# A change to a kernel

A Trainium2 kernel in raw Bass. Each change is traced through the code before it is run; then its result is given, and at the end why.

## The inputs

From the reference program:

~~~python
kernel_name = 'mk_perceiver_d2_seqx_r4_64f019'
~~~

The reference program's inputs, by name, type and shape:

~~~text
x: float32 [16, 64, 256]
ctx_1024: float32 [16, 256, 256]
mask_BxS2_ik0: int32 [16, 256]
L0_xattn_ln_l_w: float32 [256]
L0_xattn_ln_l_b: float32 [256]
L0_xattn_ln_c_w: float32 [256]
L0_xattn_ln_c_b: float32 [256]
L0_xattn_Wq: float32 [256, 1024]
L0_xattn_Wkv: float32 [256, 2048]
L0_xattn_Wo: float32 [1024, 256]
L0_xattn_bo: float32 [256]
L0_attn_wq: float32 [256, 64]
L0_attn_bq: float32 [64]
L0_attn_wqc: float32 [64, 128]
L0_attn_bqc: float32 [128]
L0_attn_wqr: float32 [256, 128]
L0_attn_bqr: float32 [128]
L0_attn_wkv: float32 [256, 64]
L0_attn_bkv: float32 [64]
L0_attn_wkr: float32 [256, 128]
L0_attn_bkr: float32 [128]
L0_attn_wkc: float32 [64, 128]
L0_attn_bkc: float32 [128]
L0_attn_wv: float32 [64, 256]
L0_attn_bv: float32 [256]
L0_attn_wo: float32 [256, 256]
L0_attn_bo: float32 [256]
L0_ffn_ln1_g: float32 [256]
L0_ffn_ln1_b: float32 [256]
L0_ffn_ln2_g: float32 [256]
L0_ffn_ln2_b: float32 [256]
L0_ffn_Wq: float32 [256, 256]
L0_ffn_Wk: float32 [256, 256]
L0_ffn_Wv: float32 [256, 256]
L0_ffn_Wo: float32 [256, 256]
L0_ffn_Wg: float32 [256, 8]
L0_ffn_W1: float32 [8, 256, 1024]
L0_ffn_b1: float32 [8, 1024]
L0_ffn_W2: float32 [8, 1024, 256]
L0_ffn_b2: float32 [8, 256]
L1_xattn_Wq: float32 [256, 256]
L1_xattn_bq: float32 [256]
L1_xattn_Wk: float32 [256, 256]
L1_xattn_bk: float32 [256]
L1_xattn_Wv: float32 [256, 256]
L1_xattn_bv: float32 [256]
L1_xattn_Wo: float32 [256, 256]
L1_xattn_bo: float32 [256]
L1_attn_W_Q: float32 [256, 256]
L1_attn_W_K: float32 [256, 256]
L1_attn_W_V: float32 [256, 256]
L1_attn_W_O: float32 [256, 256]
L1_ffn_k0: bool [512, 1024]
L1_ffn_k1: bool [1024, 1024]
L1_ffn_k2: bool [1024, 256]
L1_ffn_s0: float32 []
L1_ffn_s1: float32 []
L1_ffn_s2: float32 []
~~~

## The kernel

This version passes the check below. Parts that the changes do not touch are left out, as marked.

~~~python
from contextlib import ExitStack
import numpy as np
import concourse.bass as bass
from concourse import mybir
F32 = mybir.dt.float32
F32R = mybir.dt.float32r
BF16 = mybir.dt.bfloat16
U8 = mybir.dt.uint8
U32 = mybir.dt.uint32
I32 = mybir.dt.int32
ALU = mybir.AluOpType
ACT = mybir.ActivationFunctionType
AX_X = mybir.AxisListType.X
P = 128
B, N, D, S = 16, 64, 256, 256
T = B * N // P
KD = D // P
H = 16
INNER = 1024
VW = 66
XVW = 18
E, F = 8, 1024
FT = F // P
# ... lines 24 to 32 left out
COLS = {}
# ... lines 34 to 38 left out
def build(nc, a, out):
    with ExitStack() as ctx:
        at = [(nc.sbuf_base + 31) // 32 * 32]
        def sb(name, shape, dt=F32):
            size = int(np.prod(shape[1:])) * (1 if dt == U8 else 2 if dt == BF16 else 4)
            here = at[0]
            at[0] += (size + 31) // 32 * 32
            assert at[0] <= nc.sbuf_usable_end, (name, at[0])
            return nc.alloc_sbuf_tensor_at(name, shape, dt, offset=here)
        def sem(name):
            return ctx.enter_context(nc.semaphore(name))
        ps = ctx.enter_context(nc.psum_tensor("ps", [P, 8, 512], F32))
# ... lines 51 to 54 left out
        ident = cst[:, C_IDENT:C_IDENT + P]
        identb = sb("identb", [P, P], BF16)
        causalb = sb("causalb", [P, N], BF16)
# ... lines 58 to 65 stand in the diff
        maskT = sb("maskT", [P, B, 2])
        maskTi = sb("maskTi", [P, B, 2], I32)
        padneg = sb("padneg", [P, B, S], BF16)
        head_of = cst[:, C_HEAD:C_HEAD + 8]
        par_of = cst[:, C_PAR:C_PAR + 2]
# ... lines 71 to 89 left out
        def vec(name, i=0):
            at0, _ = COLS[name]
            return col[:, at0 + i:at0 + i + 1]
        gw = sb("gw", [P, T, 4])
        tri = nc.alloc_sbuf_tensor_at("tri", [P, P], BF16, offset=at[0])
# ... lines 95 to 119 left out
        before = sb("before", [P, P], BF16)
# ... lines 121 to 124 left out
        class X0:
# ... lines 126 to 128 left out
            latT = sb("x0latT", [P, KD, P])
# ... lines 130 to 136 left out
            pT = sb("x0pT", [P, 8, 512])
# ... lines 138 to 140 left out
            attT = sb("x0attT", [P, 8, P])
# ... lines 142 to 148 left out
        at[0] = mark
        h = sb("h", [P, D])
        h1_at = at[0]
        class SB:
            hT = sb("sa_hT", [P, KD, P])
            cqkvT = sb("cqkvT", [P, P])
            rope = sb("rope", [P, 4, P])
            qbd = [sb(f"sa_qbd{i}", [P, KD, 2, 2, N]) for i in range(3)]
# ... lines 157 to 164 stand in the diff
            attT = sb("sa_attT", [P, KD, P])
# ... lines 166 to 172 stand in the diff
        yg_at = mark1 + 4 * KD * F
        ew1 = [sb(f"ew{i}_1", [P, KD, F]) for i in range(NW)]
        ew2_at = at[0]
        ew2 = [sb(f"ew{i}_2", [P, FT, D]) for i in range(NW2)]
# ... lines 177 to 191 left out
        end_moe, at[0] = at[0], h1_at
# ... lines 193 to 197 left out
        at[0] = w_mla_at
# ... lines 199 to 201 left out
        at[0] = w_sq_at + 8 * D
# ... lines 203 to 205 left out
        at[0] = end_moe
        maskrow = nc.alloc_sbuf_tensor_at("maskrow", [P, B // 2, S], I32, offset=u_at)
        at[0] = mark1
# ... lines 209 to 228 left out
        at[0] = mark2
# ... lines 230 to 237 left out
        ld = {k: sem("ld_" + k) for k in ("x", "rest", "const", "x0q", "x0k", "x0v", "x0o", "mla", "sq0", "sq1", "xw", "pad", "wg", "b2", "zero")}
# ... lines 239 to 280 left out
        LEAD = 5
        ITEMS = [("mla", _t) for _t in range(LEAD)]
# ... lines 283 to 288 left out
        def is_mla(n):
            return 0 <= n < len(ITEMS) and ITEMS[n][0] == "mla"
        def mla_pair(n):
            return is_mla(n) and is_mla(n + 1)
        def is_ffn(n):
            return 0 <= n < len(ITEMS) and ITEMS[n][0] == "ffn"
        def routed(span, n):
            return span == 0 and n < 2 * T and is_ffn(n)
        ROWS = {(k, _t): n * T + _t for k, n in (("mla", 0), ("mlp", 5)) for _t in range(T)}
# ... lines 298 to 304 left out
        for _n in range(-2, 2 * T + 2):
# ... lines 306 to 333 left out
        def row_apply(dve, t, src, dsts, phase):
            idx, one = ROWS[phase, t], bass.ds(t, 1)
# ... lines 336 to 348 left out
            def bank(self, t, k):
                return self.banks[self.at[t, k] % len(self.banks)]
            def wait_emptied(self, eng, t, k):
                eng.wait_ge(*self.emptied[self.at[t, k]])
            def wait_filled(self, eng, t, k):
                eng.wait_ge(self.fill, self.at[t, k] + 1)
            def wait_free(self, pe, t, k):
                n = self.at[t, k] - len(self.banks)
                if n >= 0:
                    pe.wait_ge(*self.emptied[n])
        class SA:
            fill = sem("sa_fill")
            by_act = sem("sa_by_act")
            by_dve = sem("sa_by_dve")
            tri = sem("sa_tri")
            tables = sem("sa_tables")
            ready = sem("sa_ready")
            frame = sem("sa_frame")
            v_frame = sem("sa_v_frame")
            roped0 = sem("sa_roped0")
            roped = sem("sa_roped")
# ... lines 370 to 378 stand in the diff
            x_done = sem("sa_x_done")
        class C0:
            fill, by_act, by_dve = SA.fill, SA.by_act, SA.by_dve
            A_hi = sem("c0_A_hi")
            w_hi = sem("c0_w_hi")
            w_lo = sem("c0_w_lo")
# ... lines 385 to 388 left out
            exp = sem("c0_exp")
            clip = sem("c0_clip")
            pv = sem("c0_pv")
# ... lines 392 to 395 left out
        FILLS = [(("x0", 0), k) for k in ("cT0", "cT1", "K0", "K1", "lat", "K2", "K3", "q0", "q1", "A00", "A01", "A10", "A11", "v0", "v1", "A20", "A21", "A30", "A31")]
# ... lines 397 to 417 left out
        for _lo, _hi in SPANS:
            if _lo:
                FILLS += X1_FILLS
            for _n in range(_lo, _hi + (1 if _lo else 4)):
                def _at(m, *kinds):
                    return [(m, k) for k in kinds if _lo <= m < _hi]
                def _routed(m, k):
# ... lines 425 to 446 stand in the diff
        def bank_of(t, k):
            return RS.bank(("x0", t), k)
        def wait_emptied(eng, t, k):
            RS.wait_emptied(eng, ("x0", t), k)
        def wait_filled(eng, t, k):
            RS.wait_filled(eng, ("x0", t), k)
        def wait_bank(pe, t, k):
            RS.wait_free(pe, ("x0", t), k)
        S_BANK, PV_BANK = (4, 5), 6
# ... lines 456 to 558 left out
            def fill_T(t, pg):
                pe.wait_ge(C0.att, 2 * t + pg + 1)
                wait_bank(pe, t, f"T{pg}")
                dst = bank_of(t, f"T{pg}")
                for j in range(4):
                    last = nc.tensor.transpose(dst[:, j * P:j * P + P], g.att[:, 4 * pg + j, :], ident)
                last.then_inc(C0.fill, 1)
# ... lines 566 to 636 left out
            def q(t):
                wait_filled(act, t, "q0")
                nc.scalar.activation(g.qT[:, 0:4, :], bank_of(t, "q0"), ACT.Copy).then_inc(C0.by_act, 1)
# ... lines 640 to 648 left out
            def v(t, i):
                wait_filled(act, t, f"v{i}")
                nc.scalar.activation(g.v[:, i // 2, 0:8, 0:64], bank_of(t, f"v{i}").rearrange("p (h d) -> p h d", h=8), ACT.Copy).then_inc(C0.by_act, 1)
# ... lines 652 to 696 left out
        def self_tables(dve):
            nc.vector.tensor_copy(identb[:, :], ident).then_inc(setup, 1)
            nc.vector.tensor_copy(causalb[:, :], cst[:, C_CAUSAL:C_CAUSAL + N]).then_inc(setup, 1)
            nc.vector.tensor_reduce(row_is[:, :], ident.rearrange("p (r c) -> p c r", c=32)[:, 0:8, :], AX_X, ALU.add).then_inc(setup, 1)
# ... lines 701 to 704 left out
            for b in range(2):
                half = slice(64 * b, 64 * b + 64)
                nc.vector.memset(frame[half, (1 - b) * XVW:(1 - b) * XVW + XVW], 0.0)
                nc.vector.memset(frame[half, b * XVW:b * XVW + 16], 0.0)
                last = nc.vector.memset(frame[half, b * XVW + 16:b * XVW + XVW], 1.0)
# ... lines 710 to 722 stand in the diff
                xt = x[:, t, :]
# ... lines 724 to 740 left out
                nc.vector.tensor_scalar(g.cT[:, 1, :], bank_of(t, "cT1"), vec("ln_c_w", 1), vec("ln_c_b", 1), ALU.mult, ALU.add).then_inc(C0.by_dve, 1)
# ... lines 742 to 747 left out
            def q(t):
                wait_filled(dve, t, "q1")
                nc.vector.tensor_copy(g.qT[:, 4:8, :], bank_of(t, "q1")).then_inc(C0.by_dve, 1)
# ... lines 751 to 760 left out
            def v(t, i):
                wait_filled(dve, t, f"v{i}")
                nc.vector.tensor_copy(g.v[:, i // 2, 8:16, 0:64], bank_of(t, f"v{i}").rearrange("p (h d) -> p h d", h=8)).then_inc(C0.by_dve, 1)
# ... lines 764 to 773 left out
                nc.vector.tensor_copy(g.attT[:, 4:8, :], bank_of(t, "T1")).then_inc(C0.by_dve, 1)
# ... lines 775 to 868 left out
        class C1:
            fill, by_act, by_dve = SA.fill, SA.by_act, SA.by_dve
            w_hi = sem("c1_w_hi")
            w_lo = sem("c1_w_lo")
# ... lines 873 to 878 left out
            neg_hi = sem("c1_neg_hi")
            neg = sem("c1_neg")
            e_ps = sem("c1_e_ps")
            exp = sem("c1_exp")
# ... lines 883 to 885 left out
        class R1:
            def bank(t, k):
                return RS.bank(("x1", t), k)
            def wait_emptied(eng, t, k):
                RS.wait_emptied(eng, ("x1", t), k)
            def wait_filled(eng, t, k):
                RS.wait_filled(eng, ("x1", t), k)
            def wait_free(pe, t, k):
                RS.wait_free(pe, ("x1", t), k)
        Q1 = ps[:, 4:8, :]
        def pe_x1(pe):
            g = X1
            def fill_lat(t):
                pe.wait_ge(rn_done, ROW_BASE["x1"] + t + 1)
                R1.wait_free(pe, t, "lat")
                for i in range(KD):
                    last = nc.tensor.transpose(R1.bank(t, "lat")[:, i * P:i * P + P], h[:, i * P:i * P + P], ident)
                last.then_inc(C1.fill, 1)
            def fill_q(t):
                R1.wait_emptied(pe, t, "lat")
# ... lines 906 to 912 stand in the diff
                if i == 0:
                    if t == 0:
                        pe.wait_ge(C1.w_lo, 1)
# ... lines 916 to 922 left out
                last.then_inc(C1.fill, 1)
# ... lines 924 to 956 left out
            def fill_neg(t, b):
                pe.wait_ge(C1.neg, 2 * t + b + 1)
                R1.wait_free(pe, t, f"neg{b}")
                nc.tensor.transpose(R1.bank(t, f"neg{b}")[:, 0:N].bitcast(BF16), g.neg[b][:, :, :].rearrange("p r c -> p (r c)"), identb[:, :]).then_inc(C1.fill, 1)
            def exponents(t, b):
                R1.wait_emptied(pe, t, f"neg{b}")
                quad_free(t, b, True)
                for kt in range(2):
                    keys = slice(b * S + kt * P, b * S + kt * P + P)
                    for hf in range(2):
                        at0 = (2 * kt + hf) * P
# ... lines 968 to 975 left out
            def fill_pv(t, half):
# ... lines 977 to 983 left out
                for hd in range(8 * half, 8 * half + 8):
                    hf, r, par = hd // 8, hd // 2 % 4, hd % 2
                    for kt in range(2):
                        for b in range(2):
                            last = nc.tensor.matmul(R1.bank(t, "pv")[64 * b:64 * b + 64, hd * XVW:hd * XVW + XVW],
                                                    g.pT[:, b, kt, r, hf, par * N:par * N + N], g.v[t % 2][:, 2 * b + kt, hd, :],
                                                    start=(kt == 0), stop=(kt == 1), skip_group_check=True)
                if half == 1:
                    last.then_inc(C1.fill, 1)
            def fill_T(t):
                R1.wait_emptied(pe, t, "pv")
                R1.wait_free(pe, t, "T")
                for i in range(KD):
                    last = nc.tensor.transpose(R1.bank(t, "T")[:, i * P:i * P + P], g.att[:, i * P:i * P + P], ident)
                last.then_inc(C1.fill, 1)
            def fill_y(t):
# ... lines 1000 to 1006 stand in the diff
                fill_k(0, 1)
# ... lines 1008 to 1044 left out
            def k(t):
                R1.wait_filled(act, t, "k0")
                nc.scalar.activation(g.kT[t % 2][:, 0, :], R1.bank(t, "k0"), ACT.Identity, bias=vec("xbk", 0)).then_inc(C1.by_act, 1)
            def v(t):
                R1.wait_filled(act, t, "v0")
                nc.scalar.activation(g.v[t % 2][:, 0:2, :, 0:16], R1.bank(t, "v0").rearrange("p (k h d) -> p k h d", k=2, d=16), ACT.Copy).then_inc(C1.by_act, 1)
            def neg(t, b):
                R1.wait_filled(act, t, f"neg{b}")
                nc.scalar.activation(g.negT[b][:, :], R1.bank(t, f"neg{b}")[:, 0:N].bitcast(BF16), ACT.Copy).then_inc(C1.by_act, 1)
            def exps(t, b):
                act.wait_ge(C1.e_ps, 2 * t + b + 1)
                if t > 0:
                    R1.wait_filled(act, t - 1, "pv")
                for kt in range(2):
                    nc.scalar.activation(g.pT[:, b, kt, :, :, :].rearrange("p r f n -> p r (f n)"), Q1[:, :, kt * S:kt * S + S], ACT.Exp,
                                         bias=maskT[:, 2 * t + b, kt:kt + 1], scale=0.25).then_inc(C1.exp, 1)
# ... lines 1061 to 1107 left out
            def k(t):
                R1.wait_filled(dve, t, "k1")
                nc.vector.tensor_scalar(g.kT[t % 2][:, 1, :], R1.bank(t, "k1"), vec("xbk", 1), None, ALU.add).then_inc(C1.by_dve, 1)
            def v(t):
                R1.wait_filled(dve, t, "v1")
                nc.vector.tensor_copy(g.v[t % 2][:, 2:4, :, 0:16], R1.bank(t, "v1").rearrange("p (k h d) -> p k h d", k=2, d=16)).then_inc(C1.by_dve, 1)
# ... lines 1114 to 1196 left out
        def pe_self(pe, span, last):
# ... lines 1198 to 1205 left out
                    last = nc.tensor.transpose(RS.bank(n, "hT")[:, k * P:k * P + P], h[:, k * P:k * P + P], ident)
# ... lines 1207 to 1217 left out
                        last = nc.tensor.matmul(RS.bank(n, "rope")[:, i * P:i * P + P], w_mla[:, k, P + i * P:2 * P + i * P], g.hT[:, k, :],
                                                start=(k == 0), stop=(k == 1))
# ... lines 1220 to 1226 left out
            def fill_qk(n, what):
# ... lines 1228 to 1234 left out
                last.then_inc(SA.fill, 1)
            def fill_v(n):
# ... lines 1237 to 1239 left out
                else:
                    for k in range(KD):
                        last = nc.tensor.matmul(RS.bank(n, "v")[:, 0:D], g.hT[:, k, :], square(n)[:, k, 2, :], start=(k == 0), stop=(k == 1))
# ... lines 1243 to 1252 stand in the diff
                    pe.wait_ge(C0.exp, 8 * T)
                    pe.wait_ge(C0.att, 2 * T)
                if mla:
                    pe.wait_ge(SA.rope, ITEMS[n][1] + 1)
                else:
                    RS.wait_emptied(pe, n, "k")
                RS.wait_emptied(pe, n, "qkc" if mla else "q")
                causal = ITEMS[n][0] != "ffn"
                if causal:
                    for r in range(4):
                        nc.tensor.matmul(QS[:, r, 0:D], identb[:, :], causalb[:, :].rearrange("p (o n) -> p o n", o=1).broadcast_to((P, 4, N)),
# ... lines 1264 to 1301 stand in the diff
                for j in range(8):
                    r, par = divmod(j, 2)
                    for hf in range(2):
                        at_p = hf * P + par * N
                        last = nc.tensor.matmul(RS.bank(n, "pv")[64 * hf:64 * hf + 64, 2 * j * XVW:2 * j * XVW + 2 * XVW], g.pT[:, r, at_p:at_p + N],
                                                g.v[n % 3][:, 8 * hf + j, :, :].rearrange("p b d -> p (b d)"), start=True, stop=True, skip_group_check=True)
                last.then_inc(SA.fill, 1)
            def fill_T(n):
                RS.wait_emptied(pe, n, "pv")
                RS.wait_free(pe, n, "T")
                for k in range(KD):
                    last = nc.tensor.transpose(RS.bank(n, "T")[:, k * P:k * P + P], g.att[:, k * P:k * P + P], ident)
                last.then_inc(SA.fill, 1)
            def fill_y(n):
                RS.wait_emptied(pe, n, "T")
                RS.wait_free(pe, n, "y")
                for k in range(KD):
                    w = w_mlao[:, k, :] if ITEMS[n][0] == "mla" else square(n)[:, k, 3, :]
                    last = nc.tensor.matmul(RS.bank(n, "y")[:, 0:D], g.attT[:, k, :], w, start=(k == 0), stop=(k == 1))
                last.then_inc(SA.fill, 1)
# ... lines 1322 to 1327 left out
            def fill_router(n):
                RS.wait_emptied(pe, n, "mT")
                RS.wait_free(pe, n, "router")
                for k in range(KD):
                    last = nc.tensor.matmul(RS.bank(n, "router")[:, 0:E], g.mT[:, k, :], wg[:, k, 0:E], start=(k == 0), stop=(k == 1))
                last.then_inc(SA.fill, 1)
# ... lines 1334 to 1349 left out
            def keep_clock(bank, k):
                for _ in range(k):
                    nc.tensor.matmul(bank[:, 0:D], ident, w_sq[span][:, 0, 0, :], start=True, stop=True, skip_group_check=True)
# ... lines 1353 to 1377 left out
            else:
# ... lines 1379 to 1401 left out
                RS.wait_free(pe, ("x1", t), "pv")
# ... lines 1403 to 1406 left out
                x1_T(t)
                fill_qk(lo + 2, "q")
# ... lines 1409 to 1416 stand in the diff
                        scores(n + 1)
                    if n == hi - 3:
# ... lines 1419 to 1443 stand in the diff
                    if n == lo + 1:
                        fill_rope(n + 2)
                    if ahead:
# ... lines 1447 to 1452 left out
                else:
                    if ahead:
                        scores(n + 1)
                    begun = span == 1 and n == lo
                    if front and not begun:
# ... lines 1458 to 1489 stand in the diff
                    fill_hT(n + 3)
                if routed(span, n - 2):
                    fill_mT(n - 2)
                if routed(span, n - 3):
# ... lines 1494 to 1502 left out
        def act_self(act, span, last):
            lo, hi = SPANS[span]
            g = SB
            def hT(n):
# ... lines 1507 to 1517 left out
            def qkc(n):
# ... lines 1519 to 1523 left out
                nc.scalar.activation(g.kT[n % 3][:, 0, :], bank[:, P:2 * P], ACT.Gelu, bias=vec("bkc")).then_inc(SA.by_act, 1)
            def rope(n):
                act.wait_ge(SA.roped, ITEMS[n][1] + 1)
                for par in range(2):
                    nc.scalar.activation(g.qbd[n % 3][:, 1, :, par, :], g.rope[:, 0, :].rearrange("p (b n) -> p b n", b=2), ACT.Gelu, scale=par_of[:, par:par + 1])
                nc.scalar.activation(g.kT[n % 3][:, 1, :], g.rope[:, 2, :], ACT.Gelu).then_inc(SA.rope, 1)
            def q(n):
                RS.wait_filled(act, n, "q")
                for par in range(2):
# ... lines 1533 to 1551 stand in the diff
                attT_b = g.attT[:, :, :].rearrange("p k (b n) -> p k b n", b=2)
                if ITEMS[n][0] == "mla":
                    for k in range(KD):
                        last = nc.scalar.activation(attT_b[:, k, :, :], bank[:, k, :, :], ACT.Identity, bias=vec("bv0", k))
                else:
                    last = nc.scalar.activation(attT_b, bank, ACT.Copy)
                last.then_inc(SA.by_act, 1)
            def mT(n):
# ... lines 1560 to 1562 left out
                last.then_inc(SA.by_act, 1)
            if span == 0:
                act.wait_ge(SA.tables, 2)
# ... lines 1566 to 1569 left out
                rope(lo)
                hT(lo + 1)
                lat(lo + 1)
# ... lines 1573 to 1625 stand in the diff
                    mT(n - 2)
                if span == 0 and n in (2, 4):
                    expert_upper(act, 0, n // 2 - 1)
                if span == 1 and n == hi - 3:
                    ff_upper(act, 2)
                    ff_upper(act, 3)
                if span == 1 and lo + 2 <= n < lo + 6:
# ... lines 1633 to 1639 stand in the diff
            row_apply(dve, t, x[:, t, :], [h[:, :]], stage)
        def dve_self(dve, span, last):
            lo, hi = SPANS[span]
            g = SB
            def norm(n):
                stage, t = ITEMS[n]
                if n > lo:
                    RS.wait_filled(dve, n - 1, "hT")
                row_apply(dve, t, x[:, t, :], [u[:, t, :], h[:, :]] if stage == "ffn" else [h[:, :]], stage)
            def rotate(n):
                RS.wait_filled(dve, n, "rope")
                cos, sin = cst[:, C_COS:C_COS + P], cst[:, C_SIN:C_SIN + P]
                for i, (bias, tab) in enumerate((("bqr", cos), ("bqs", sin), ("bkr", cos), ("bks", sin))):
                    last = nc.vector.scalar_tensor_tensor(g.rope[:, i, :], RS.bank(n, "rope")[:, i * P:i * P + P], vec(bias), tab, ALU.add, ALU.mult)
                last.then_inc(SA.by_dve, 1)
                RS.wait_emptied(dve, n, "rope")
                nc.vector.tensor_tensor(g.rope[:, 0, :], g.rope[:, 0, :], g.rope[:, 1, :], ALU.add)
                nc.vector.tensor_tensor(g.rope[:, 2, :], g.rope[:, 2, :], g.rope[:, 3, :], ALU.add).then_inc(SA.roped, 1)
            def v(n):
                RS.wait_filled(dve, n, "v")
                dve.wait_ge(SA.v_frame, 3 * span + 3)
                for b in range(2):
# ... lines 1662 to 1679 stand in the diff
                    RS.wait_filled(dve, n - 1, "T")
                pv = RS.bank(n, "pv")[:, 0:H * XVW].rearrange("p (j b d) -> p j b d", j=8, b=2)
                rinv = g.rinv[:, :].rearrange("p (j b) -> p j b", b=2)
                nc.vector.reciprocal(rinv, pv[:, :, :, 16]).then_inc(SA.rinv, 1)
                dve.wait_ge(SA.rinv, n + 1)
                nc.vector.tensor_tensor(g.att[:, :].rearrange("p (b j d) -> p j b d", b=2, j=8), pv[:, :, :, 0:16],
                                        g.rinv[:, :].rearrange("p (j b o) -> p j b o", b=2, o=1).broadcast_to((P, 8, 2, 16)), ALU.mult).then_inc(SA.by_dve, 1)
# ... lines 1687 to 1716 left out
            else:
                dve_ff_start(dve)
# ... lines 1719 to 1737 stand in the diff
                if ahead:
# ... lines 1739 to 1741 left out
                if is_mla(n + 2):
# ... lines 1743 to 1752 stand in the diff
                        ff_norm(dve, 2 + i)
                if span == 1 and n > hi - 3:
                    f = 3 * (n - hi + 2)
                    for i in range(f + 1, min(f + 3, FT)):
                        ff_split(dve, i)
# ... lines 1758 to 1760 left out
                final = n - hi if span == 0 else None
                if final == 1:
# ... lines 1763 to 1770 stand in the diff
                    moe_norm(n - 2)
                if final == -2:
# ... lines 1773 to 1980 left out
        def expert_upper(act, b, i):
# ... lines 1982 to 1985 left out
            nc.scalar.activation(ew2_hi[b % 2][:, sl, :], ew2[b % NW2][:, sl, :], ACT.Copy).then_inc(MO.w_hi, 1)
        def expert_lower(dve, b, i):
            sl = slice(NF * i, NF * i + NF)
            dve.wait_ge(MO.w_hi, NP * b + i + 1)
            nc.vector.tensor_tensor(ew2_lo[b % NW2][:, sl, :], ew2[b % NW2][:, sl, :], ew2_hi[b % 2][:, sl, :].bitcast(F32), ALU.subtract).then_inc(MO.w_lo, 1)
# ... lines 1991 to 2000 stand in the diff
                    pe.wait_ge(MO.gate, 1)
# ... lines 2002 to 2213 left out
            xT_hi = sem("ff_xT_hi")
# ... lines 2215 to 2238 left out
        def ff_rows(pe, t):
            pe.wait_ge(rn_done, ROW_BASE["mlp"] + t + 1)
            if t < 6:
                RS.wait_free(pe, ("ff", t), "T")
            else:
                RS.wait_emptied(pe, *FILLS[last_fill[t % 2]])
            for k in range(KD):
                last = nc.tensor.transpose(ff_bank(t)[:, k * P:k * P + P], fn[t % 2][:, k * P:k * P + P], ident)
            last.then_inc(SA.fill if t < 6 else FF.xT_ps, 1)
# ... lines 2248 to 2253 left out
        def ff_upper(act, t):
            i = t % 4
            if t < 6:
                RS.wait_filled(act, ("ff", t), "T")
            else:
                act.wait_ge(FF.xT_ps, t - 5)
            nc.scalar.activation(fxT[0][:, :, i * P:i * P + P], ff_bank(t)[:, 0:D].rearrange("p (k n) -> p k n", k=2), ACT.Copy).then_inc(FF.xT_hi, 1)
# ... lines 2261 to 2368 left out
        def _(sp):
            def whole(dst, src, s):
                sp.dma_start(dst, src).then_inc(s, 16)
            def weight(name):
                return a[name].rearrange("(k p) n -> p k n", p=P)
# ... lines 2374 to 2414 left out
            with sp.Fori(0, T // 2 - 1) as i:
                for s in range(2):
                    sp.wait_ge(ln_done, 2 * (2 * i + s) + 2)
                    ctx_tile(2 * i + s + 2, s)
# ... lines 2419 to 2426 stand in the diff
            nothing = padneg.rearrange("p b s -> p (b s)").bitcast(F32)
            for i, n in enumerate((8, 8, 7)):
                whole(moe_in.rearrange("(p r) d -> p (r d)", p=P)[:, 8 * D * i:8 * D * i + n * D], nothing[:, 0:n * D], ld["zero"])
            def rows_of(b):
                sp.wait_ge(MO.xT_ps, max(b - NG, 1))
                sp.dma_start(xg[b % NG][:, :], block_rows(moe_in, b)).then_inc(ld_xg[b % NG], 16)
            def expert_in(b):
                if b < E:
                    return slice(b, b + 1)
                sp.wait_ge(MO.owner, 1)
# ... lines 2437 to 2453 left out
            for b in range(NB):
# ... lines 2455 to 2466 left out
                else:
                    store_of(b - 1)
                    if b + NW - 1 < NB:
                        first_of(b + NW - 1)
                    if b + NW2 - 1 < NB:
# ... lines 2472 to 2477 stand in the diff
            store_of(NB - 1)
            for t in range(2, T):
                sp.wait_ge(C1.cT, t - 1)
                ctx_blocks(t, t % 2)
            sp.wait_ge(C1.x_done, T)
# ... lines 2483 to 2486 left out
            for c in range(4):
                sp.wait_ge(FF.y_free, 2 * c + 4)
                sp.dma_start(out_v[:, 2 * c:2 * c + 2, :], x[:, 2 * c:2 * c + 2, :]).then_inc(stored, 16)
# ... lines 2490 to 2493 left out
        def _(pool):
# ... lines 2495 to 2508 left out
        def _(act):
# ... lines 2510 to 2514 left out
            x1 = x1_tiles()
# ... lines 2516 to 2518 left out
        def _(dve):
# ... lines 2520 to 2551 left out
    half = lambda v: np.concatenate([v[64:], v[:64]])
# ... lines 2553 to 2580 left out
~~~

## The check

Each version is built for the chip and then run in the instruction-level simulator with its race detector on. The run must end, and the outputs must be finite and agree with the reference within bounds. A version can fail by a data race, a semaphore race, a deadlock, NaN or inf, wrong values, a read of memory that it has not written, or a refusal by the build. The simulator fills memory that was never written with NaN and refuses most reads of bytes that still belong to an earlier tile.

## Change 1, to the kernel above

~~~diff
--- before.py
+++ after.py
@@ -58,8 +58,6 @@
         one_row = sb("one_row", [P, P], BF16)
         frame = sb("frame", [P, 2 * XVW])
         pick_row = sb("pick_row", [P, 2, P], BF16)
-        pick_neg = sb("pick_neg", [P, 2, P], BF16)
-        causalTb = sb("causalTb", [P, N], BF16)
         bqc_par = sb("bqc_par", [P, 2])
         exp_next = sb("exp_next", [P, 1])
         row_is = sb("row_is", [P, 8])
@@ -157,8 +155,6 @@
             kT = [sb(f"sa_kT{i}", [P, KD, P]) for i in range(3)]
             v = [sb(f"sa_v{i}", [P, H, 2, XVW]) for i in range(3)]
             max = sb("sa_max", [P, 4, 4])
-            neg = sb("sa_neg", [P, 4, 32], BF16)
-            negT = sb("sa_negT", [P, P], BF16)
             pT = sb("sa_pT", [P, 4, D])
             rinv = sb("sa_rinv", [P, H])
             att = sb("sa_att", [P, D])
@@ -166,7 +162,9 @@
             mT = sb("sa_mT", [P, KD, P])
         u_at = at[0]
         u = sb("u", [P, T, D])
-        xw = sb("xw", [P, KD, 4, D])
+        xw_at = at[0]
+        xw = sb("xw", [P, 4, KD, D])
+        sa_P = [nc.alloc_sbuf_tensor_at(f"sa_P{i}", [P, 4, D], F32, offset=xw_at + 16 * D * i) for i in range(2)]
         ffs = sb("ffs", [P, 2])
         minus1 = sb("minus1", [P, 1])
         mark1 = at[0]
@@ -370,9 +368,7 @@
             rope = sem("sa_rope")
             s_ps = sem("sa_s_ps")
             max = sem("sa_max")
-            neg_hi = sem("sa_neg_hi")
-            neg = sem("sa_neg")
-            e_ps = sem("sa_e_ps")
+            shift = sem("sa_shift")
             exp = sem("sa_exp")
             rinv = sem("sa_rinv")
             x_bias = sem("sa_x_bias")
@@ -425,22 +421,23 @@
                     return [(m, k)] if routed(_lo, m) else []
                 def _ff(kind, *which):
                     return [(("ff", t), kind) for t in which] if _lo else []
-                FILLS += _at(_n, "neg")
                 if _lo and _n >= _hi - 3:
                     if _n == _hi - 3:
-                        FILLS += _at(_n + 2, "k", "q") + _at(_n - 1, "pv") + _ff("T", 0, 1) + _at(_n + 2, "v") + _at(_n - 1, "T", "y") + _ff("T", 2, 3)
+                        FILLS += _at(_n + 2, "k", "q") + _at(_n - 1, "pv") + _at(_n, "P0", "P1") + _ff("T", 0, 1) + _at(_n - 1, "T") + _at(_n + 2, "v") + _at(_n - 1, "y") + _ff("T", 2, 3)
+                    elif _n < _hi:
+                        f = 3 * (_n - _hi + 2)
+                        FILLS += _ff("h", f, f + 1) + _at(_n - 1, "pv") + _at(_n, "P0", "P1") + _at(_n - 1, "T") + _ff("h", f + 2) + _at(_n - 1, "y")
                     else:
-                        f = 3 * (_n - _hi + 2)
-                        FILLS += _ff("h", f, f + 1) + _at(_n - 1, "pv") + _ff("h", *range(f + 2, min(f + 3, FT))) + _ff("T", 4, 5) * (_n == _hi) + _at(_n - 1, "T", "y")
+                        FILLS += _ff("h", 6) + _at(_n - 1, "pv") + _ff("h", 7) + _at(_n - 1, "T") + _ff("T", 4, 5) + _at(_n - 1, "y")
                     continue
                 FILLS += _at(_n + 2, *(("lat", "rope", "qkc") if is_mla(_n + 2) else ("k", "q") if not _lo or _n > _lo else ())) + _at(_n - 1, "pv")
                 _early = mla_pair(_n + 2)
-                FILLS += _routed(_n - 3, "router") + _at(_n + 2, "v") + _at(_n + 3, "hT") * _early + _at(_n - 1, "T", "y")
+                FILLS += _at(_n, "P0", "P1") + _at(_n - 1, "T") + _at(_n + 2, "v") + _routed(_n - 3, "router") + _at(_n + 3, "hT") * _early + _at(_n - 1, "y")
                 FILLS += _at(_n + 3, "hT") * (not _early) + _routed(_n - 2, "mT") + _routed(_n - 3, "rank")
-        _more = [(n, "v") for n, (k, _) in enumerate(ITEMS) if k == "mla"] + [(n, k) for n, k in FILLS if k[0] == "A"]
+        _more = [(n, k) for n in range(3 * T) for k in ("v", "P1")] + [(n, k) for n, k in FILLS if k[0] == "A"]
         _more += [(("ff", t), "T") for t in range(6)]
         _more += [(("x1", t), k) for t in range(T) for k in ("q", "k1")]
-        RS = Ring([ps[:, i, :] for i in range(4)], FILLS, ("cT1", "q1", "K1", "K3", "v1", "v3", "v5", "v7", "T1", "rope", "k", "pv", "y", "y2", "router", "rank"),
+        RS = Ring([ps[:, i, :] for i in range(4)], FILLS, ("cT1", "q1", "K1", "K3", "v1", "v3", "v5", "v7", "T1", "rope", "pv", "y", "y2", "router", "rank"),
                   SA.fill, SA.by_act, SA.by_dve, _more)
         QS = ps[:, 4:8, :]
         last_fill = [max(n for n in range(len(FILLS)) if n % 4 == i) for i in range(4)]
@@ -710,13 +707,7 @@
             last.then_inc(SA.frame, 1)
             route_start(dve)
             dve.wait_ge(SA.tri, 1)
-            nc.vector.tensor_scalar(bqc_par[:, :], par_of, vec("bqc"), None, ALU.mult).then_inc(SA.tables, 1)
-            for b in range(2):
-                nc.vector.tensor_copy(causalTb[64 * b:64 * b + 64, :], tri[64 * b:64 * b + 64, 64 * b:64 * b + 64])
-                for hf in range(2):
-                    one = row_is[:, 2 * b + hf:2 * b + hf + 1], row_is[:, 4 + 2 * b + hf:5 + 2 * b + hf]
-                    last = nc.vector.tensor_tensor(pick_neg[:, hf, 64 * b:64 * b + 64], one[0].broadcast_to((P, N)), one[1].broadcast_to((P, N)), ALU.add)
-            last.then_inc(SA.tables, 1)
+            nc.vector.tensor_scalar(bqc_par[:, :], par_of, vec("bqc"), None, ALU.mult).then_inc(SA.tables, 2)
         def dve_x0(dve):
             g = X0
             def norm(t, part):
@@ -906,7 +897,7 @@
                 R1.wait_free(pe, t, "q")
                 for i in range(KD):
                     for k in range(KD):
-                        last = nc.tensor.matmul(R1.bank(t, "q")[:, i * P:i * P + P], xw[:, k, 0, i * P:i * P + P], g.latT[:, k, :],
+                        last = nc.tensor.matmul(R1.bank(t, "q")[:, i * P:i * P + P], xw[:, 0, k, i * P:i * P + P], g.latT[:, k, :],
                                                 start=(k == 0), stop=(k == KD - 1))
                 last.then_inc(C1.fill, 1)
             def fill_k(t, i):
@@ -1000,7 +991,7 @@
                 R1.wait_emptied(pe, t, "T")
                 R1.wait_free(pe, t, "y")
                 for k in range(KD):
-                    last = nc.tensor.matmul(R1.bank(t, "y")[:, 0:D], g.attT[:, k, :], xw[:, k, 3, :], start=(k == 0), stop=(k == KD - 1))
+                    last = nc.tensor.matmul(R1.bank(t, "y")[:, 0:D], g.attT[:, k, :], xw[:, 3, k, :], start=(k == 0), stop=(k == KD - 1))
                 last.then_inc(C1.fill, 1)
             def tiles():
                 fill_k(0, 0)
@@ -1243,10 +1234,8 @@
                 last.then_inc(SA.fill, 1)
             def scores(n):
                 mla = ITEMS[n][0] == "mla"
-                if n > lo + 1:
-                    pe.wait_ge(SA.exp, n - 1)
-                elif n > lo:
-                    pe.wait_ge(SA.max, n)
+                if n > lo:
+                    pe.wait_ge(SA.shift, n)
                 elif n > 0:
                     pe.wait_ge(C1.exp, 4 * T)
                 else:
@@ -1264,38 +1253,22 @@
                                          start=True, stop=False, skip_group_check=True)
                 for b in range(2):
                     for hf in range(2):
-                        at0 = (2 * b + hf) * N
+                        at0 = (2 * hf + b) * N
                         for r in range(4):
                             last = nc.tensor.matmul(QS[:, r, at0:at0 + N], g.qbd[n % 3][32 * r:32 * r + 32, hf, b, :, :].rearrange("p a n -> p (a n)"),
                                                     g.kT[n % 3][32 * r:32 * r + 32, hf, b * N:b * N + N], start=not causal, stop=True, skip_group_check=True)
                 last.then_inc(SA.s_ps, 1)
-            def fill_neg(n):
-                pe.wait_ge(SA.neg, n + 1)
-                RS.wait_free(pe, n, "neg")
-                nc.tensor.transpose(RS.bank(n, "neg")[:, 0:N].bitcast(BF16), g.neg[:, :, :].rearrange("p r c -> p (r c)"), identb[:, :]).then_inc(SA.fill, 1)
-            def exponents(n):
-                RS.wait_emptied(pe, n, "neg")
-                if n + 1 < hi:
-                    pe.wait_ge(SA.max, n + 2)
-                else:
-                    pe.wait_ge(SA.exp, n)
-                causal = ITEMS[n][0] != "ffn"
-                if causal:
-                    for r in range(4):
-                        nc.tensor.matmul(QS[:, r, 0:D], identb[:, :], causalTb[:, :].rearrange("p (o n) -> p o n", o=1).broadcast_to((P, 4, N)),
-                                         start=True, stop=False, skip_group_check=True)
-                for hf in range(2):
-                    for r in range(4):
-                        nc.tensor.matmul(QS[:, r, hf * P:hf * P + P], pick_neg[32 * r:32 * r + 32, hf, :], g.negT[32 * r:32 * r + 32, :],
-                                         start=not causal, stop=False, skip_group_check=True)
-                    for b in range(2):
-                        for r in range(4):
-                            last = nc.tensor.matmul(QS[64 * b:64 * b + 64, r, hf * P:hf * P + P], g.kT[n % 3][32 * r:32 * r + 32, hf, b * N:b * N + N],
-                                                    g.qbd[n % 3][32 * r:32 * r + 32, hf, b, :, :].rearrange("p a n -> p (a n)"),
-                                                    start=False, stop=True, skip_group_check=True)
-                last.then_inc(SA.e_ps, 1)
+            def fill_P(n, half):
+                if half == 0:
+                    pe.wait_ge(SA.exp, n + 1)
+                RS.wait_free(pe, n, f"P{half}")
+                for i in range(4):
+                    r, hf = 2 * half + i // 2, i % 2
+                    last = nc.tensor.transpose(RS.bank(n, f"P{half}")[:, i * P:i * P + P], sa_P[n % 2][:, r, hf * P:hf * P + P], ident)
+                last.then_inc(SA.fill, 1)
             def fill_pv(n):
-                pe.wait_ge(SA.exp, n + 1)
+                RS.wait_emptied(pe, n, "P0")
+                RS.wait_emptied(pe, n, "P1")
                 pe.wait_ge(SA.v_frame, 3 * span + 3)
                 RS.wait_emptied(pe, n, "v")
                 RS.wait_free(pe, n, "pv")
@@ -1409,8 +1382,6 @@
                 x1_y(t)
             for n in range(lo, hi + (4, 1)[span]):
                 here, ahead, front, back = lo <= n < hi, lo <= n + 1 < hi, n + 2 < hi, lo <= n - 1 < hi
-                if here:
-                    fill_neg(n)
                 if span == 1 and n >= hi - 3:
                     f = 3 * (n - hi + 2)
                     if ahead:
@@ -1419,25 +1390,32 @@
                         fill_qk(n + 2, "k")
                         fill_qk(n + 2, "q")
                         fill_pv(n - 1)
+                        fill_P(n, 0)
+                        fill_P(n, 1)
                         ff_rows(pe, 0)
                         ff_rows(pe, 1)
+                        fill_T(n - 1)
                         fill_v(n + 2)
-                    else:
+                        fill_y(n - 1)
+                        ff_rows(pe, 2)
+                        ff_rows(pe, 3)
+                    elif here:
                         ff_hidden(pe, f)
                         ff_hidden(pe, f + 1)
                         fill_pv(n - 1)
-                        if f + 2 < FT:
-                            ff_hidden(pe, f + 2)
-                        else:
-                            ff_rows(pe, 4)
-                            ff_rows(pe, 5)
-                    fill_T(n - 1)
-                    if here:
-                        exponents(n)
-                    fill_y(n - 1)
-                    if n == hi - 3:
-                        ff_rows(pe, 2)
-                        ff_rows(pe, 3)
+                        fill_P(n, 0)
+                        fill_P(n, 1)
+                        fill_T(n - 1)
+                        ff_hidden(pe, f + 2)
+                        fill_y(n - 1)
+                    else:
+                        ff_hidden(pe, f)
+                        fill_pv(n - 1)
+                        ff_hidden(pe, f + 1)
+                        fill_T(n - 1)
+                        ff_rows(pe, 4)
+                        ff_rows(pe, 5)
+                        fill_y(n - 1)
                     continue
                 if is_mla(n + 2):
                     fill_lat(n + 2)
@@ -1458,32 +1436,30 @@
                         fill_qk(n + 2, "k")
                     if front and not begun:
                         fill_qk(n + 2, "q")
-                    if span == 0 and hi - 2 <= n <= hi:
-                        RS.wait_free(pe, n - 1, "T")
-                        keep_clock(RS.bank(n - 1, "T"), 3 if n == hi - 2 else 2)
                     if back:
                         fill_pv(n - 1)
                 final = n - hi if span == 0 else None
-                if routed(span, n - 3):
-                    fill_router(n - 3)
+                if here:
+                    fill_P(n, 0)
+                    fill_P(n, 1)
                 if final == 1:
                     place(3)
                 if final == 2:
                     place(5)
+                if final in (-2, -1, 0):
+                    RS.wait_free(pe, n - 1, "T")
+                    keep_clock(RS.bank(n - 1, "T"), 4 if final == -1 else 3)
+                if back:
+                    fill_T(n - 1)
                 if front:
                     fill_v(n + 2)
+                if routed(span, n - 3):
+                    fill_router(n - 3)
                 early = mla_pair(n + 2)
                 if early:
                     fill_hT(n + 3)
-                if final == -1:
-                    RS.wait_free(pe, n - 1, "T")
-                    keep_clock(RS.bank(n - 1, "T"), 2)
                 if final == 0:
                     place(0)
-                if back:
-                    fill_T(n - 1)
-                if here:
-                    exponents(n)
                 if back:
                     fill_y(n - 1)
                 if not early and n + 3 < hi:
@@ -1533,19 +1509,17 @@
                     last = nc.scalar.activation(g.qbd[n % 3][:, :, :, par, :], RS.bank(n, "q")[:, 0:D].rearrange("p (k b n) -> p k b n", k=2, b=2), ACT.Copy,
                                                 scale=par_of[:, par:par + 1])
                 last.then_inc(SA.by_act, 1)
-            def v(n):
-                RS.wait_filled(act, n, "v")
-                act.wait_ge(SA.v_frame, 3 * span + 3)
-                for b in range(2):
-                    half = slice(64 * b, 64 * b + 64)
-                    last = nc.scalar.activation(g.v[n % 3][half, :, b, 0:16], RS.bank(n, "v")[half, 0:D].rearrange("p (h d) -> p h d", h=H), ACT.Copy)
-                last.then_inc(SA.by_act, 1)
-            def neg(n):
-                RS.wait_filled(act, n, "neg")
-                nc.scalar.activation(g.negT[:, :], RS.bank(n, "neg")[:, 0:N].bitcast(BF16), ACT.Copy).then_inc(SA.by_act, 1)
+            def k(n):
+                RS.wait_filled(act, n, "k")
+                nc.scalar.activation(g.kT[n % 3][:, :, :], RS.bank(n, "k")[:, 0:D].rearrange("p (k n) -> p k n", k=KD), ACT.Copy).then_inc(SA.by_act, 1)
             def exps(n):
-                act.wait_ge(SA.e_ps, n + 1)
-                nc.scalar.activation(g.pT[:, :, :], QS[:, :, 0:D], ACT.Exp, scale=0.25).then_inc(SA.exp, 1)
+                act.wait_ge(SA.shift, n + 1)
+                nc.scalar.activation(sa_P[n % 2][:, :, :], sa_P[n % 2][:, :, :], ACT.Exp, scale=0.25).then_inc(SA.exp, 1)
+            def pT_lower(n):
+                RS.wait_filled(act, n, "P0")
+                if n > lo:
+                    RS.wait_filled(act, n - 1, "pv")
+                nc.scalar.activation(g.pT[:, 0:2, :], RS.bank(n, "P0").rearrange("p (r k) -> p r k", r=2), ACT.Copy).then_inc(SA.by_act, 1)
             def attT(n):
                 RS.wait_filled(act, n, "T")
                 bank = RS.bank(n, "T")[:, 0:D].rearrange("p (b k n) -> p k b n", b=2, k=KD)
@@ -1573,53 +1547,60 @@
                 qkc(lo + 1)
                 hT(lo + 2)
                 rope(lo + 1)
+                exps(lo)
             else:
                 act.wait_ge(pool_setup, 9)
                 x1_neg, x1_attT, x1_exps = last
                 t = T - 1
                 hT(lo)
+                k(lo)
                 x1_neg(t, 0)
                 x1_attT(t - 1)
                 q(lo)
-                v(lo)
                 hT(lo + 1)
                 x1_neg(t, 1)
                 x1_exps(t, 0)
+                k(lo + 1)
                 q(lo + 1)
-                v(lo + 1)
                 hT(lo + 2)
                 x1_exps(t, 1)
+                k(lo + 2)
                 x1_attT(t)
                 q(lo + 2)
+                exps(lo)
             for n in range(lo, hi + (2, 1)[span]):
-                here, front, back = lo <= n < hi, n + 2 < hi, lo <= n - 1 < hi
-                if here:
-                    neg(n)
+                here, ahead, front, back = lo <= n < hi, n + 1 < hi, n + 2 < hi, lo <= n - 1 < hi
                 if span == 1 and n > hi - 3:
                     f = 3 * (n - hi + 2)
-                    for i in range(f, min(f + 3, FT)):
-                        ff_relu(act, i)
-                if span == 1 and n == hi:
-                    ff_upper(act, 4)
-                    ff_upper(act, 5)
+                    ff_relu(act, f)
+                    if here:
+                        ff_relu(act, f + 1)
                 if is_mla(n + 2):
                     lat(n + 2)
                     qkc(n + 2)
                     rope(n + 2)
-                    if mla_pair(n + 2):
-                        hT(n + 3)
                     nc.scalar.activation(exp_next[:, :], eps[:, 0:1], ACT.Exp)
-                elif front:
-                    if span == 0 or n > lo:
-                        q(n + 2)
-                    if span == 1 and n == hi - 3:
-                        ff_upper(act, 0)
-                        ff_upper(act, 1)
-                    v(n + 2)
+                elif front and (span == 0 or n > lo):
+                    k(n + 2)
+                    q(n + 2)
+                if here:
+                    pT_lower(n)
+                if span == 1 and n == hi - 3:
+                    ff_upper(act, 0)
+                    ff_upper(act, 1)
+                if span == 1 and n == hi:
+                    ff_relu(act, FT - 1)
                 if back:
                     attT(n - 1)
-                if here:
-                    exps(n)
+                if mla_pair(n + 2):
+                    hT(n + 3)
+                if span == 1 and hi - 3 < n < hi:
+                    ff_relu(act, 3 * (n - hi + 2) + 2)
+                if span == 1 and n == hi:
+                    ff_upper(act, 4)
+                    ff_upper(act, 5)
+                if ahead:
+                    exps(n + 1)
                 if n + 3 < hi and not mla_pair(n + 2):
                     hT(n + 3)
                 if routed(span, n - 2):
@@ -1633,7 +1614,7 @@
                     for i in range(2):
                         act_ff_weights(act, 2 * (n - lo - 2) + i)
         def self_begin(dve, span):
-            nc.vector.memset(SB.neg[:, :, :], 0.0).then_inc(SA.ready, 1)
+            dve.sem_inc(SA.ready, 1)
             if span == 1:
                 R1.wait_filled(dve, T - 1, "lat")
             stage, t = ITEMS[SPANS[span][0]]
@@ -1662,18 +1643,23 @@
                     half = slice(64 * b, 64 * b + 64)
                     last = nc.vector.tensor_copy(g.v[n % 3][half, :, b, 0:16], RS.bank(n, "v")[half, 0:D].rearrange("p (h d) -> p h d", h=H))
                 last.then_inc(SA.by_dve, 1)
-            def k(n):
-                RS.wait_filled(dve, n, "k")
-                nc.vector.tensor_copy(g.kT[n % 3][:, :, :], RS.bank(n, "k")[:, 0:D].rearrange("p (k n) -> p k n", k=KD)).then_inc(SA.by_dve, 1)
+            def pT_upper(n):
+                RS.wait_filled(dve, n, "P1")
+                if n > lo:
+                    RS.wait_filled(dve, n - 1, "pv")
+                nc.vector.tensor_copy(g.pT[:, 2:4, :], RS.bank(n, "P1").rearrange("p (r k) -> p r k", r=2)).then_inc(SA.by_dve, 1)
             def maximum(n):
                 dve.wait_ge(SA.s_ps, n + 1)
                 nc.vector.tensor_reduce(g.max[:, :, :], QS[:, :, 0:D].rearrange("p r (f k) -> p r f k", f=4), AX_X, ALU.max).then_inc(SA.max, 1)
                 dve.wait_ge(SA.max, n + 1)
-                if n > lo:
-                    RS.wait_filled(dve, n - 1, "neg")
-                nc.vector.tensor_scalar(g.neg[:, :, 0:4], g.max[:, :, :], -1.0, None, ALU.mult).then_inc(SA.neg_hi, 1)
-                dve.wait_ge(SA.neg_hi, n + 1)
-                nc.vector.scalar_tensor_tensor(g.neg[:, :, 4:8], g.max[:, :, :], -1.0, g.neg[:, :, 0:4], ALU.mult, ALU.subtract).then_inc(SA.neg, 1)
+                if n > 1:
+                    RS.wait_filled(dve, n - 2, "P1")
+                if span == 1 and n == lo:
+                    RS.wait_filled(dve, ("x1", T - 1), "q")
+                if span == 1 and n == lo + 1:
+                    RS.wait_filled(dve, ("x1", T - 1), "y")
+                nc.vector.tensor_tensor(sa_P[n % 2][:, :, :].rearrange("p r (f k) -> p r f k", f=4), QS[:, :, 0:D].rearrange("p r (f k) -> p r f k", f=4),
+                                        g.max[:, :, :].rearrange("p r (f o) -> p r f o", o=1).broadcast_to((P, 4, 4, N)), ALU.subtract).then_inc(SA.shift, 1)
             def attend(n):
                 RS.wait_filled(dve, n, "pv")
                 if n > lo:
@@ -1719,19 +1705,18 @@
                 x1_maximum, x1_attend, x1_residual = last
                 t = T - 1
                 x1_maximum(t, 0)
-                k(lo)
                 x1_attend(t - 1)
                 norm(lo + 1)
                 x1_maximum(t, 1)
+                v(lo)
                 norm(lo + 2)
                 x1_residual(t - 1)
-                k(lo + 1)
-                k(lo + 2)
+                v(lo + 1)
                 x1_attend(t)
                 maximum(lo)
                 x1_residual(t)
             for n in range(lo, hi + (4, 1)[span]):
-                ahead, front, back = lo <= n + 1 < hi, n + 2 < hi, lo <= n - 1 < hi
+                here, ahead, front, back = lo <= n < hi, lo <= n + 1 < hi, n + 2 < hi, lo <= n - 1 < hi
                 if span == 1 and n == hi - 3:
                     ff_norm(dve, 0)
                     ff_norm(dve, 1)
@@ -1743,10 +1728,12 @@
                     if mla_pair(n + 2):
                         norm(n + 3)
                     rotate(n + 2)
-                elif front and (span == 0 or n > lo):
-                    k(n + 2)
                 if back:
                     attend(n - 1)
+                if here:
+                    pT_upper(n)
+                if front:
+                    v(n + 2)
                 if span == 1 and n == hi - 3:
                     for i in range(2):
                         ff_lower(dve, i)
@@ -1763,8 +1750,6 @@
                     moe_norm(n - 2)
                 if routed(span, n - 4) or routed(span, n - 3):
                     route_slot_top(dve, n - 4 if routed(span, n - 4) else None, n - 3 if routed(span, n - 3) else None)
-                if is_mla(n + 2):
-                    v(n + 2)
                 if n + 3 < hi and not mla_pair(n + 2):
                     norm(n + 3)
                 if routed(span, n - 2) and final != 1:
@@ -1991,10 +1976,10 @@
         def x1_weights_upper(act):
             act.wait_ge(ld["xw"], 64)
             act.wait_ge(MO.h_ps, NP * (NB - NW + 1))
-            nc.scalar.activation(X1.w_hi[:, :, :, :], xw[:, :, 1:3, :], ACT.Copy).then_inc(C1.w_hi, 1)
+            nc.scalar.activation(X1.w_hi[:, :, :, :], xw[:, 1:3, :, :].rearrange("p w k d -> p k w d"), ACT.Copy).then_inc(C1.w_hi, 1)
         def x1_weights_lower(dve):
             dve.wait_ge(C1.w_hi, 1)
-            nc.vector.tensor_tensor(X1.w_lo[:, :, :, :], xw[:, :, 1:3, :], X1.w_hi[:, :, :, :].bitcast(F32), ALU.subtract).then_inc(C1.w_lo, 1)
+            nc.vector.tensor_tensor(X1.w_lo[:, :, :, :], xw[:, 1:3, :, :].rearrange("p w k d -> p k w d"), X1.w_hi[:, :, :, :].bitcast(F32), ALU.subtract).then_inc(C1.w_lo, 1)
         def pe_moe(pe):
             def gates_T(i):
                 if i == 0:
@@ -2419,8 +2404,6 @@
             sp.wait_ge(C0.x_done, T)
             sp.wait_ge(pool_setup, 8)
             whole(b2[0:E, :], a["L0_ffn_b2"], ld["b2"])
-            for i, w in enumerate(("Wq", "Wk", "Wv", "Wo")):
-                whole(xw[:, :, i, :], weight("L1_xattn_" + w), ld["xw"])
             for e in range(NW):
                 expert_first(e, slice(e, e + 1))
                 expert_second(e, slice(e, e + 1))
@@ -2472,6 +2455,10 @@
                         second_of(b + NW2 - 1)
                 if b + PLACED + NG < NB:
                     rows_of(b + PLACED + NG)
+                if b == 9:
+                    RS.wait_filled(sp, 2 * T - 1, "P1")
+                    for i, w in enumerate(("Wq", "Wk", "Wv", "Wo")):
+                        whole(xw[:, i, :, :], weight("L1_xattn_" + w), ld["xw"])
                 if b in (NB - 3, NB - 2):
                     sp.wait_ge(MO.pad, 2)
                     ctx_blocks(b - NB + 3, b - NB + 3)
~~~

### Trace

1. Inventory.
 - Tables: `pick_neg`, `causalTb`, `sa_neg` and `sa_negT` go.
 - `xw` becomes `[P, 4, KD, D]`. `sa_P0/1` alias it at `xw_at` and `xw_at + 4096`.
 - Semaphores `neg_hi`, `neg`, `e_ps` go; `shift` comes.
 - FILLS drops "neg", adds "P0","P1" and moves T, v and router. The DVE-emptied set loses "k" and now holds v and P1 for all 24 items.
 - `SA.tables` gets one increment of 2.
 - x1 weight indices are swapped.
 - PE: `scores` gate and column order change, `fill_P` is new, the loop is reordered.
 - ACT takes k; DVE takes v. Each copies half of `pT`.
 - `exps` works in place on `sa_P`. `maximum` subtracts into `sa_P`.
 - `self_begin` uses `sem_inc`.
 - The xw DMA moves to b == 9 behind the P1 fill of item 15.

2. Space. `xw` holds 4·2·256·4 = 8192 bytes per partition. Each `sa_P` is 4·256·4 = 4096, so the two fill it exactly and end at `mark1`. Removed buffers free 512+128+256+256 bytes; nothing grows.

3. Does the transposed layout match what `fill_pv` reads? The scores put row (par, n) and key of batch b at column `(2 * hf + b) * N`, so columns hf·128..+128 hold b·64+key. `fill_P` half 1, i=3 gives r=3, hf=1, bank columns 384..511. `pT[:, 2:4, :]` takes those as r=3, columns 128..255. That is `hf * P + par * N`, as `fill_pv` slices. The maximum uses f = (hf, b), and the broadcast subtraction uses the same f. The causal mask sits in query-by-key orientation, repeats every 64 columns, and is now inside the exponent as well. With a mask far below the maximum, exp gives 0. The layout agrees.

4. Operand legality. The subtraction reads one PSUM tensor, `QS`, plus SBUF `g.max`, with three free dims. That respects the Trainium skill's PSUM rule that VectorE takes at most one PSUM tensor input. `g.max` is a fresh same-engine result, and `dve.wait_ge(SA.max, n + 1)` stands between. The fp32 transposes write 512 fp32 columns, one full bank.

5. Is `QS` rewritten too early? `scores(n)` waits `SA.shift` ≥ n, so item n-1's subtraction has completed. The last read of `QS` is now that subtraction. For n=16, `C1.exp` 4T stays. At the end of span 0, `fill_P(15, 0)` waited exp 16, which follows shift 16, so later users of banks 4 to 7 on PE are safe.

6. `sa_P` hazards, n=2: DVE writes `sa_P0` after `wait_filled(n-2, "P1")`, so the PE reads of item 0 are finished. ACT exp waits shift 3. PE transposes wait exp 3. For n=0 and 1 nothing earlier in self-attention used it. `pT`: both copying engines wait pv(n-1) filled, and `fill_pv(n)` waits both P0 and P1 emptied.

7. Ring order, middle trip. FILLS: k, q, pv(n-1), P0, P1, T(n-1), v(n+2), router, [hT], y, hT, mT, rank. PE calls follow it exactly.
 - ACT empties k, q, P0, T, hT, mT in that order.
 - DVE empties pv, P1, v; router, y and rank come after the printed `v`, in lines partly omitted.
 - For mla, lat, rope, qkc are unchanged; the early hT is after attT on ACT, as after T in FILLS.

8. Tail, span 1 (hi=24).
 - n=21: PE k, q, pv, P0, P1, ff T0, T1, T, v, y, ff T2, T3. ACT: k, q, pT_lower, ff 0, 1, attT.
 - n=22: h0, h1, pv, P0, P1, T, h2, y, with ACT relu 0, 1, pT_lower, attT, relu 2.
 - n=23 gives h3, h4, then h5.
 - n=24: h6, pv, h7, T, ff T4, T5, y; ACT relu 6, relu 7, attT, ff 4, 5.
 All agree. The net change is +1 fill per item, 24 in all, a multiple of four, so final bank phases stay.

9. Deadlock? In trip n the DVE runs maximum(n+1), needing scores(n+1). PE issues that before `fill_pv(n-1)`, and its shift gate n+1 was met one trip earlier. ACT `pT_lower(n)` needs pv(n-1) and P0(n), neither of which waits on a later ACT item: exp(n) was issued in the previous trip, and exp(lo) in the prologue. At n=22, P1 needs h0's bank and T needs h1's; ACT empties both first. No cycle in printed lines.

10. Span 1 prologue. `X1_FILLS` is left out. Printed `x1_T(t)` then q(lo+2) fits ACT's k(lo+2), attT(t), q(lo+2). The DVE order pv(t-1), v(lo), y(t-1), v(lo+1), pv(t) fits the former order, where y(t-1) preceded k(lo+1). v(lo+2) is emptied in trip lo, where PE fills it. k(lo) before neg(t,0) cannot be confirmed, but nothing printed contradicts it.

11. xw lifetime. SP at b == 9 waits for the P1 fill of item 15. The PE completes matmuls in order, so P0 and P1 of items 14 and 15 are read out. Does SP block itself? MoE follows span 0 on PE and needs nothing from block 9's load to reach that fill. The consumer still waits `ld["xw"]` 64 = 4·16. Item 16 overwrites Wq and Wk: `wait_filled(("x1", T-1), "q")` covers Wq. Wk's reads by ACT and DVE precede `C1.w_lo`, on which PE x1 depends. Item 17 overwrites Wv and Wo after "y". The parity 16%2=0 is right.

12. Start of span 0: could `sa_P0` overlay live X0 bytes? The old DMA waited `C0.x_done`; that guard no longer precedes the first write. `scores(0)` waits C0.exp 64 and C0.att 16. X0's size and the x0 tail order are left out, so no fault can be shown; this remains a risk.

13. `dve.sem_inc(SA.ready, 1)` replaces a memset's completion increment. Where the increment is a sequencer operation, it does not by itself certify earlier DVE work that may still be in flight, as the Trainium skill's PSUM page warns. The last X0 copies by DVE are covered through `by_dve`, PE and the y fill, if the x0 residual comes first; the waiter is not printed. The removed memset itself needs no cover.

14. `then_inc(SA.tables, 2)` on a compute instruction: the skill's overview says compute semaphores increment by 1. Whether the builder refuses 2 is not shown. The waiter `act.wait_ge(SA.tables, 2)` is satisfied with one producer. `bqc_par` is its last product, and the removed tables have no remaining readers.

15. `keep_clock` writes bank T(n-1) after `wait_free`; `fill_T` then overwrites it on the same engine before any reader is signalled. Three trips, n=14, 15, 16, are sound.

16. Weighing. No printed line yields a fault. The riskiest new access is `sa_P` over `xw`; for x1 it is closed by the "q" and "y" waits and for reloading by the P1 wait on SP. Open are X0 overlap, `sem_inc` and the increment of 2. The forecast is a pass, with a data race as the chief alternative.

Verdict before the run: it passes the check (chance of passing: 68 in 100).

### Result

The version failed with a data race.

~~~text
PsumBankConflict: PSUM bank conflict (core 0): PE WRITE(ps) and the earlier DVE READ(ps) both use PSUM bank 1, partitions 0-31, and nothing orders them: the earlier instruction is DVE instruction #1336 and engine PE is only synchronized with DVE instructions through #1335.
Prior Instruction I-6293 : DVE TensorTensor wait:S[ff_xT_hi]>=1 out=[dt.float32r@fxT1_248_set:[[1024, 128], [512, 2], [1, 128]]] in=[dt.float32@ps_set+512:[[4096, 128], [1, 256]], dt.float32@fxT0_247_set:[[1024, 128], [512, 2], [1, 128]]] op=AluOpType.subtract  update:S[sa_by_dve]++1
Current Instruction I-13992 :  PE Matmult wait:S[sa_by_dve]>=282 out=[dt.float32@ps_set+512:[[4096, 128], [1, 256]]] in=[dt.float32@w_sq1_65_set+768:[[2048, 128], [1, 256]], dt.float32@sa_attT_154_set:[[256, 128], [1, 128]]] start_tensor_calc=True stop_tensor_calc=False tile_size=(128, 128) tile_position=(0, 0) 
~~~

## Trying a fix

The message sets the PE write of bank 1 (matmul with `w_sq` and `sa_attT`: `fill_y`) against `ff_lower(dve, 0)`, which reads that bank and raises `sa_by_dve`. In trip 21 FILLS has P1(21), ff T0, ff T1, T(20), v(23), y(20). With four banks, y(20) reuses ff T0's bank and waits for the count that FILLS order gives T0: 282. But the change put DVE's `if front: v(n + 2)` before the `ff_lower` loop. So v(23) raises the count to 282, ending with DVE #1335, while `ff_lower(0)`, #1336, still reads. DVE must empty in FILLS order. Moving `v` behind the loop does this and leaves the new PE order and FILLS alone; reordering those would shift banks and ACT counts. Other printed DVE trips show no such inversion.

~~~diff
--- before.py
+++ after.py
@@ -1733,10 +1733,10 @@
                 if here:
                     pT_upper(n)
-                if front:
-                    v(n + 2)
                 if span == 1 and n == hi - 3:
                     for i in range(2):
                         ff_lower(dve, i)
                         ff_norm(dve, 2 + i)
+                if front:
+                    v(n + 2)
                 if span == 1 and n > hi - 3:
                     f = 3 * (n - hi + 2)
~~~

DVE now empties P1(21), ff T0, ff T1, v(23), then y(20), so count 282 belongs to `ff_lower(0)`. PE fills T0 and T1 before v(23), and ACT runs both `ff_upper` calls before `attT(20)`, so the moved wait closes no cycle. Totals and space stay the same, and other trips keep their order. The risk is a further fault in trips 22 to 24 or in left-out feed-forward lines, which the first fault would have hidden; a pass is likely. Chance of passing: 86 in 100.

The patched version passed the check.

The run confirms that the reordered DVE calls clear the race, and the check finds no further fault in the patched version; it was not run on a chip. It cures the fault, giving up only an earlier `v(n + 2)`, now behind `ff_lower` and `ff_norm`. "would shift banks and ACT counts" is half false: ACT's counts would stay, since DVE empties v and ff T. That #1335 is v's copy is likely, as `ff_lower` is left out.

## Why change 1 failed

A wait on the shared count covers a fill only if DVE's increment for that fill is among those counted, and emptying in FILLS order ensures this. The lines of `Ring` that build `emptied` are left out; that they count in FILLS order is read from `wait_free`, the arguments of `RS` and the message. ACT emptied these v fills before the change, so their place could not upset DVE's count. ff T 2 likewise waited one short of ff T 1; no run shows that pair. On a chip, the Trainium skill's PSUM page says, such an overlap raises `PSUM_COLLISION` and mostly gives the reader wrong data.

The trace in hindsight. Step 8 went wrong. For n=21 it listed the PE order and the ACT order, never DVE's, and closed with "All agree". Step 7 had checked "DVE empties pv, P1, v", but for a middle trip, where no ff T stands between P1 and v. The special trip was assumed to follow.

The printed code was enough to show the inversion: `_ff("T", 0, 1)` precedes `_at(_n + 2, "v")` in FILLS, `_more` gives both to DVE, and the DVE hunk shows `v(n + 2)` above the `ff_lower` loop.

Step 16's "No printed line yields a fault" falls with it. Its "data race" alternative was the right class, but was tied to none of these lines.

Step 2 has a small slip that plays no part in this failure. The two `sa_P` buffers fill `xw` exactly, but they end where `ffs` begins. `mark1` is taken only after `ffs` and `minus1`, which `sb` pads to 32 bytes each, so it lies 64 bytes further on.

The risks left open in steps 12 to 14 (X0 overlap, `sem_inc`, the increment of 2) are unchanged in the patched version, so the check objects to none of them. That does not settle them for a chip.

To carry over. When a bank's emptying moves to another engine or to another place in its program, and emptied-waits are counts on one shared semaphore, compare that engine's own program order with the declared fill order in every special trip, not only in a middle one.
